# A change to a kernel

A Trainium2 kernel in raw Bass. Each change is traced through the code before it is run; then its result is given, and at the end why.

## The inputs

From the reference program:

~~~python
kernel_name = 'mk_flamingo_gated_d4_seqx_r8_d970b9'
~~~

The reference program's inputs, by name, type and shape:

~~~text
x: float32 [4, 256, 256]
ctx_512: float32 [4, 256, 64]
g_xattn: float32 [4]
g_ffn: float32 [4]
L0_xattn_Wq: float32 [64, 64]
L0_xattn_Wk: float32 [64, 64]
L0_xattn_gamma_raw: float32 []
L0_ffn_gate_w: float32 [16, 256]
L0_ffn_w13: float32 [16, 352, 256]
L0_ffn_w2: float32 [16, 256, 176]
L0_ffn_sw13: float32 [704, 256]
L0_ffn_sw2: float32 [256, 352]
L1_xattn_Wq: float32 [2048, 256]
L1_xattn_w_kc_q: float32 [16, 128, 192]
L1_xattn_w_kc_kv: float32 [16, 128, 64]
L1_xattn_W_qr: float32 [16, 192, 64]
L1_xattn_W_kr: float32 [16, 64, 64]
L1_xattn_Wo: float32 [256, 2048]
L1_ffn_w1: float32 [704, 256]
L1_ffn_w2: float32 [704, 256]
L1_ffn_w3: float32 [256, 704]
L2_xattn_Wc: float32 [256, 256]
L2_xattn_bc: float32 [256]
L2_ffn_W_base: float32 [256, 256]
L2_ffn_b_base: float32 [256]
L2_ffn_W_router: float32 [8, 256]
L2_ffn_A_w: float32 [8, 8, 256]
L2_ffn_B_w: float32 [8, 256, 8]
L3_xattn_Wq: float32 [256, 256]
L3_xattn_Wkv_expand: float32 [512, 64]
L3_xattn_Wout: float32 [256, 256]
L3_ffn_Wr: float32 [256, 8]
L3_ffn_br: float32 [8]
L3_ffn_Wd: float32 [8, 256, 16]
L3_ffn_bd: float32 [8, 16]
L3_ffn_Wu: float32 [8, 16, 256]
L3_ffn_bu: float32 [8, 256]
~~~

## The kernel

This version passes the check below. Parts that the changes do not touch are left out, as marked.

~~~python
from contextlib import ExitStack
import concourse.bass as bass
from concourse import mybir
F32 = mybir.dt.float32
BF16 = mybir.dt.bfloat16
ACT = mybir.ActivationFunctionType
ALU = mybir.AluOpType
AX = mybir.AxisListType.X
P = 128
NB = 4
S = 256
D = 256
TILES = NB * S // P
# ... lines 14 to 21 left out
PART = E0 + 1
H1 = 704
CH1 = -(-H1 // P)
E2, R2 = 8, 8
E3, R3 = 8, 16
LOW = -3.0e38
BONUS = 3.0 * (1.0 - 1.0 / 625.0)
KEY_HEADS = {"grouped": 4, "causal": NH}
ROWS = 6 * 16
ALL_ROWS = ROWS + 3
FOLD_AT = 3
# ... lines 33 to 46 stand in the diff
    projected = [(0, "q", b, 0), (1, "k", b, 0)] if phase == "causal" else []
    values = [(5 - t, "v", b, t) for t in range(2)]
# ... lines 49 to 54 stand in the diff
        return [(h % 2, "s", b, h) for h in (2 * n, 2 * n + 1)] if b < NB and 0 <= n < NH // 2 else []
    order = sum(front(phase, 0), [])
    for hp in range(NH // 2 + 1):
        if stacked:
# ... lines 59 to 64 left out
    if stacked:
        order += sum(front(phase, 1), [])
    for b in range(NB):
        ahead = b + 1 < NB
# ... lines 69 to 74 stand in the diff
            if stacked:
                order += scores(b + 1, hp - 1)
            if hp and (phase == "latent" or hp % 2 == 0):
                order.append((6, "o", b, hp - 1 if phase == "latent" else hp // 2 - 1))
            if not stacked:
                order += scores(b + 1, hp)
            elif ahead and hp < NH // 2:
# ... lines 82 to 89 stand in the diff
            order.append((7, "max", b + 1, 0))
            if not stacked:
                order.append((7, "turn", b + 1, 0))
# ... lines 93 to 98 stand in the diff
    for b in range(NB):
        order += [("router", b, 0), ("combine", b, 0)]
# ... lines 101 to 109 left out
    for phase in PHASES:
        if phase in ATTENTIONS:
# ... lines 112 to 117 left out
BANK_FILLS = all_fills()
def fills_before(phase, bank):
    for n, key in enumerate(BANK_FILLS[bank]):
        if key[0] in PHASES[PHASES.index(phase):]:
            return n
    return len(BANK_FILLS[bank])
def fill(phase, bank, b, k):
    return fills_before(phase, bank) + b * FILLS[phase][bank] + k + 1
def fill_at(phase, what, b, k=0):
    for bank, keys in BANK_FILLS.items():
        if (phase, what, b, k) in keys:
            return bank, keys.index((phase, what, b, k)) + 1
    raise KeyError((phase, what, b, k))
def build(nc, a, out):
    with ExitStack() as ctx:
        def sb(name, shape, dt=F32):
            return ctx.enter_context(nc.sbuf_tensor(name, shape, dt))
        def sem(name):
            return ctx.enter_context(nc.semaphore(name))
        PS = ctx.enter_context(nc.psum_tensor("PS", [P, 8, 512], F32))
        X = sb("X", [P, TILES, D])
        XN = sb("XN", [P, 2, D])
        XT = [sb(f"XT{p}", [P, 2, S]) for p in range(2)]
# ... lines 141 to 146 left out
        ident = sb("ident", [P, P])
        identb = sb("identb", [P, P], BF16)
        ones = sb("ones", [P, P])
        gates = sb("gates", [P, 9])
        TG = sb("TG", [P, 9])
# ... lines 152 to 163 left out
        NMAX = sb("NMAX", [P, 2])
        EX = sb("EX", [P, 2, 16])
        Z = sb("Z", [P, 2])
        RZ = sb("RZ", [P, 2])
        SC = sb("SC", [P, 2, 18])
        T8 = sb("T8", [P, 2, 8])
        REP = sb("REP", [P, 2, 18])
        CM = sb("CM", [P, 2, PART])
        SU = sb("SU", [P, 2])
# ... lines 173 to 181 left out
            def cut(parts, *shape):
                n = 1
                for x in shape:
                    n *= x
                v = flat[0:parts, at[0]:at[0] + n]
                at[0] += n
                assert at[0] <= flat.shape[1]
                if len(shape) == 2:
                    return v.rearrange("p (a b) -> p a b", a=shape[0])
                if len(shape) == 3:
                    return v.rearrange("p (a b c) -> p a b c", a=shape[0], b=shape[1])
                return v
            return cut
        arena = sb("arena", [P, 8992])
# ... lines 196 to 202 left out
        cut = areas(arena, 0)
# ... lines 204 to 206 left out
        NM = cut(P, 2, NH)
        NMT = cut(NH, S)
        RD = cut(P, 2, S)
        cut = areas(arena, 0)
# ... lines 211 to 216 stand in the diff
        qk0 = areas(W_d_flat, 0)(DC, 2, NB * S)
        mlp_w = sb("mlp_w", [P, 4 * H1 + CH1 * D])
        cut = areas(mlp_w, 0)
# ... lines 220 to 230 left out
        cut = areas(W_d_flat, 0)
# ... lines 232 to 234 left out
        cut = areas(mlp_w, 0)
        KS = [half(cut, ALL_ROWS, NH, S) for _ in range(2)]
        NM3, RM = sb("NM3", [NH, 3, S], BF16), sb("RM", [NH, S])
        cut = areas(W_g[:, :, :].rearrange("p a b -> p (a b)"), 0)
# ... lines 239 to 241 left out
        wb_2 = cut(P, 2, D)
        ra_2 = cut(P, 2, E2 + E2 * R2)
        bt_2 = cut(E2 * R2, D)
        biasb_2 = cut(1, D)
        cut = areas(W_u[:, :, :].rearrange("p a b -> p (a b)"), 0)
# ... lines 247 to 249 left out
        dr_3 = cut(P, 2, E3 * R3 + E3)
        bdr_3 = cut(1, E3 * R3 + E3)
        wu_3 = cut(E3 * R3, D)
        bu_3 = cut(E3, D)
# ... lines 254 to 258 left out
        cut = areas(mlp_w, 0)
# ... lines 260 to 263 left out
        HD = areas(arena, 0)(P, CH1, S)
        HW = sb("HW", [P, 2, P])
# ... lines 266 to 271 stand in the diff
        filled = [sem(f"bank_filled{k}") for k in range(8)]
        drained = [sem(f"bank_drained{k}") for k in range(8)]
        consts_set = sem("consts_set")
        ident_ready = sem("ident_ready")
        first_loaded = sem("first_loaded")
        fold_loaded = [sem(f"fold_loaded{n}") for n in range(2)]
        down_loaded = sem("down_loaded")
        router_loaded = sem("router_loaded")
        expert_loaded = [sem(f"expert_loaded{k}") for k in range(3)]
        rope_loaded = sem("rope_loaded")
        mlp_loaded = sem("mlp_loaded")
        late_loaded = sem("late_loaded")
# ... lines 284 to 286 left out
        gates_ready = sem("gates_ready")
        qk_filled, qk_copied = sem("qk_filled"), sem("qk_copied")
        sim_filled, sim_scaled, sg_ready = sem("sim_filled"), sem("sim_scaled"), sem("sg_ready")
        masked = sem("masked")
        graph_added = sem("graph_added")
        mv_ready, rstd_ready, xn_ready = sem("mv_ready"), sem("rstd_ready"), sem("xn_ready")
        nmax_ready, comb_ready = sem("nmax_ready"), sem("comb_ready")
        tanh_ready, h_used = sem("tanh_ready"), sem("h_used")
        kv_ready = sem("kv_ready")
        max_placed, max_split = sem("max_placed"), sem("max_split")
        parts_ready, ones_set = sem("parts_ready"), sem("ones_set")
        abs_ready, thr_ready, ternary_ready = sem("abs_ready"), sem("thr_ready"), sem("ternary_ready")
# ... lines 299 to 305 stand in the diff
                for p in range(2):
                    body(j * 2 + p, p, (j * 2 + 1) if p == 0 else (j * -2 + 2))
        def pre_no(phase, b):
            return PHASES.index(phase) * NB + b + 1
        N_FIRST = 5
        @block.sync
        def _(sp):
            xv = a["x"].rearrange("(t p) d -> p t d", p=P)
            sp.dma_start(ctxT[0:DC, :], a["ctxT"]).then_inc(first_loaded, 16)
            sp.dma_start(wqk0[:, :, :], a["wqk0"]).then_inc(first_loaded, 16)
            sp.dma_start(ident[:, :], a["ident"]).then_inc(first_loaded, 16)
            sp.dma_start(gates[:, :], a["gates"]).then_inc(first_loaded, 16)
# ... lines 318 to 359 left out
            def place_max(phase):
                for b in range(NB):
                    if phase == "latent":
                        bank, value = fill_at(phase, "max", b)
                        sp.wait_ge(drained[bank], value)
                        sp.dma_start(qT1[b % 2][DC:DC + 1, :, :], NMT).then_inc(max_placed, 16)
                        continue
                    sp.wait_ge(max_split, b + 1 + (NB if phase == "causal" else 0))
                    for part in range(3):
                        row = ROWS + part
                        sp.dma_start(QS[b % 2][row:row + 1, :, :], NM3[:, part, :]).then_inc(max_placed, 16)
            place_max("latent")
            sp.wait_ge(filled[6], fill("ternary", 6, NB - 1, 0))
            for p in range(2):
                sp.dma_start(KS[p][ROWS:ALL_ROWS, :, :], a["key_ones"]).then_inc(ones_set, 16)
            place_max("grouped")
# ... lines 376 to 382 stand in the diff
        @block.gpsimd
        def _(pool):
            def rstd(n, first=False):
                pool.wait_ge(mv_ready, n + 1)
                if not first:
                    pool.wait_ge(xn_ready, n)
                pool.tensor_tensor(RS[:, :], MV[:, :, 1], eps[:, :], ALU.add).then_inc(g_step, 1)
                pool.wait_ge(g_step, n + 1)
                pool.tensor_tensor(RS[:, :], RS[:, :], neg_half[:, :], ALU.pow).then_inc(rstd_ready, 1)
# ... lines 392 to 395 left out
            BASE = NB
            def prepare(phase):
                def body(b, p, nb):
                    rstd(pre_no(phase, b) + BASE)
                return body
# ... lines 401 to 432 left out
            for k, (w, c) in enumerate(((w12[:, 0:2, :], 0), (w12[:, 2:4, :], 1), (w3[:, 0:5, :], 2),
# ... lines 434 to 441 left out
                pool.wait_ge(ternary_ready, 3 * k + 2)
# ... lines 443 to 455 stand in the diff
            act.activation(TG[:, 0:8], gates[:, 0:8], ACT.Tanh)
            act.activation(TG[:, 8:9], gates[:, 8:9], ACT.Tanh, scale=0.5).then_inc(gates_ready, 1)
            act.activation(identb[:, :], ident[:, :], ACT.Copy).then_inc(ident_ready, 1)
            for k in range(2):
                act.wait_ge(qk_filled, k + 1)
                act.activation(qk0[:, k, :], PS[0:DC, 4 + 2 * k:6 + 2 * k, :].rearrange("p a b -> p (a b)"),
                               ACT.Copy).then_inc(qk_copied, 1)
# ... lines 463 to 471 left out
            def evacuate(phase, what, b, k, *copies):
                bank, value = fill_at(phase, what, b, k)
                act.wait_ge(filled[bank], value)
                for dst, src in copies:
                    last = act.activation(dst, src, ACT.Copy)
                last.then_inc(drained[bank], 1)
# ... lines 478 to 486 left out
            def xt_out(value, p):
                act.wait_ge(filled[7], value)
                act.activation(XT[p][:, :, :], PS[:, 7, :].rearrange("p (c s) -> p c s", c=2), ACT.Copy) \
                    .then_inc(drained[7], 1)
# ... lines 491 to 556 left out
            def ternary(b, p, nb):
                for k in range(CH1):
# ... lines 559 to 562 left out
                    else:
                        act.wait_ge(drained[(k + 1) % 3], fill("ternary", (k + 1) % 3, b, -1))
# ... lines 565 to 568 left out
            def values_out(phase, b):
                for t in range(2):
                    evacuate(phase, "v", b, t, (VB[b % 2][:, t, :], PS[:, 5 - t, :]))
            def stacks_out(phase, b, n):
                for bank, what, _, _ in stacks(phase, b, n):
# ... lines 574 to 579 stand in the diff
                    stacks_out(phase, 0, n)
                xt_out(fill_at(phase, "turn", 0)[1], 1)
                values_out(phase, 1)
                n = 512 if phase == "grouped" else 384
                for b in range(NB):
                    ahead = b < NB - 1
# ... lines 586 to 591 stand in the diff
                            act.wait_ge(filled[6], fill_at(phase, "o", b, g - 1)[1])
                        for e in range(2):
                            bank, value = fill_at(phase, "st", b, 2 * hp + e)
                            act.wait_ge(filled[bank], value)
                            act.activation(probs[:, s, e, 0:n], PS[:, bank, 0:n], ACT.Exp, scale=0.25) \
                                .then_inc(drained[bank], 1)
                        if ahead:
# ... lines 599 to 633 stand in the diff
            parts = [0]
            def part():
                k = parts[0] % 4
                parts[0] += 1
                dve.memset(carrier[:, k:k + 1], 0.0)
            def start(at_):
                done[0], done[1] = at_, 0
            def link(ins):
                ins.then_inc(v_step, 1)
                done[1] += 1
                dve.wait_ge(v_step, done[0] + done[1])
            def loop(name, body, count):
                base = v_total[0]
                def one(b, p, nb):
                    start(base + b * count)
                    body(b, p, nb)
                    assert done[1] == count, (name, done[1])
                pairs(dve, one)
                v_total[0] = base + NB * count
                start(v_total[0])
            v_total = [0]
            def stats(b):
                link(dve.bn_stats(BN[:, 0, :], X[:, b * 2, :]))
                link(dve.bn_stats(BN[:, 1, :], X[:, b * 2 + 1, :]))
                part()
                dve.bn_aggr(MV[:, 0, :], BN[:, 0, :])
                dve.bn_aggr(MV[:, 1, :], BN[:, 1, :]).then_inc(mv_ready, 1)
            def normalise(n, b, used):
                dve.wait_ge(rstd_ready, n + 1)
                if used is not None:
                    dve.wait_ge(filled[7], used)
                for i in range(2):
                    last = dve.tensor_scalar(XN[:, i, :], X[:, b * 2 + i, :], MV[:, i, 0:1], RS[:, i:i + 1],
                                             ALU.subtract, ALU.mult)
                last.then_inc(xn_ready, 1)
            def prepare_stats(phase, b, nb):
                stats(nb)
            def prepare_norm(phase, b, nb):
                normalise(pre_no(phase, b) + NB, nb, fill(phase, 7, b, -1))
            def add_residual(phase, b, k, gate):
                dve.wait_ge(filled[6], fill(phase, 6, b, k))
                xb = X[:, bass.ds(b * 2, 2), :]
                dve.scalar_tensor_tensor(xb, PS[:, 6, :].rearrange("p (a d) -> p a d", a=2), gate, xb,
                                         ALU.mult, ALU.add).then_inc(drained[6], 1)
                dve.wait_ge(drained[6], fill(phase, 6, b, k))
# ... lines 679 to 825 left out
            def sequence():
                start(v_total[0])
            def sequence_end():
                v_total[0] = done[0] + done[1]
                start(v_total[0])
            def prepare_next(phase, b, counted=False):
                nb = (b + 1) % NB
                if not counted:
# ... lines 834 to 840 stand in the diff
                xb = X[:, 2 * b:2 * b + 2, :]
                dve.scalar_tensor_tensor(xb, PS[:, bank, :].rearrange("p (a d) -> p a d", a=2), gate, xb,
                                         ALU.mult, ALU.add).then_inc(drained[bank], 1)
                dve.wait_ge(drained[bank], value)
            def maximum(phase, b, h):
# ... lines 846 to 849 left out
                if phase == "causal":
                    dve.tensor_reduce(NM[:, 0, h:h + 1], PS[:, bank, 0:P], AX, ALU.max, negate=True)
                    dve.tensor_reduce(NM[:, 1, h:h + 1], PS[:, bank, S:2 * S], AX, ALU.max,
                                      negate=True).then_inc(drained[bank], 1)
# ... lines 854 to 877 left out
            def ternary(b, p, nb):
# ... lines 879 to 920 left out
            def over_denominator(phase, b, g):
                bank, value = fill_at(phase, "den", b, g)
                dve.wait_ge(filled[bank], value)
# ... lines 924 to 929 stand in the diff
                prepare_next(phase, 0)
                for h in range(NH):
                    maximum(phase, 0, h)
                split_max(phase, 0)
# ... lines 934 to 949 stand in the diff
                    if b + 2 < NB:
                        split_operands(phase, b + 2)
                    over_denominator(phase, b, 3)
# ... lines 953 to 1030 stand in the diff
            pe.wait_ge(consts_set, 1)
            for k in range(8):
# ... lines 1033 to 1046 left out
            def begin(phase, what, b, k=0):
                bank, value = fill_at(phase, what, b, k)
                pe.wait_ge(drained[bank], value - 1)
                return bank
# ... lines 1051 to 1080 left out
            def turn(n, drain, value):
                pe.wait_ge(xn_ready, n + 1)
                if drain is not None:
                    pe.wait_ge(drained[7], drain)
                for c in range(2):
                    for i in range(2):
                        last = pe.transpose(PS[:, 7, c * S + i * P:c * S + (i + 1) * P],
                                            XN[:, i, c * P:(c + 1) * P], ident[:, :])
                last.then_inc(filled[7], 1)
            def prepare(phase, b):
                k = FILLS[phase][7] - 1
                turn(pre_no(phase, b) + NB, fill(phase, 7, b, k - 1), None)
            def free(phase, k, b, n):
                pe.wait_ge(drained[k], fill(phase, k, b, n - 1))
# ... lines 1095 to 1101 left out
            for b in range(NB):
# ... lines 1103 to 1128 left out
                def down(c):
# ... lines 1130 to 1134 left out
                    for f, e, f0, m in chunks(c):
                        for i in range(2):
                            last = mm(PS[:, 6, i * D:(i + 1) * D], H[0:m, c % 2, e, i * P:(i + 1) * P],
                                      W_d[0:m, f, :], start=f == 0 and i == 0, stop=f == CH0 - 1,
                                      skip_group_check=True)
# ... lines 1140 to 1171 left out
            def turned_max(phase, b):
# ... lines 1173 to 1175 left out
                bank = begin(phase, "max", b)
                for i in range(2):
                    last = pe.transpose(PS[0:NH, bank, i * P:(i + 1) * P], NM[:, i, :], ident[:, :])
# ... lines 1179 to 1185 stand in the diff
                else:
                    pe.wait_ge(drained[7], fill_at(phase, "turn", b - 1)[1])
# ... lines 1188 to 1279 left out
            def attention(phase):
# ... lines 1281 to 1348 left out
                def values(b, hp):
# ... lines 1350 to 1352 left out
                    for e in range(2):
# ... lines 1354 to 1357 left out
                        for t in range(2):
                            q0 = P if causal and t == 1 else 0
                            last = mm(PS[32 * j:32 * j + 32, 6, q0:S], VB[b % 2][:, t, h * 32:(h + 1) * 32],
                                      probs[:, s, e, t * S:t * S + S - q0], start=t == 0, stop=t == 1,
                                      skip_group_check=True)
                    last.then_inc(probs_used if s == 0 else filled[6], 1)
                def denominators(b, g):
                    bank, value = fill_at(phase, "o", b, g)
                    pe.wait_ge(drained[bank], value)
# ... lines 1367 to 1372 stand in the diff
                    if hp:
# ... lines 1374 to 1380 left out
                operands(1, "values")
# ... lines 1382 to 1387 stand in the diff
                    for hp in range(NH // 2 + 1):
# ... lines 1389 to 1397 left out
                        if ahead and hp < NH // 2:
# ... lines 1399 to 1406 stand in the diff
                        turned_max(phase, b + 1)
# ... lines 1408 to 1412 left out
                    for g in range(4):
                        pe.wait_ge(norm_ready, (b + (NB if causal else 0)) * 4 + g + 1)
                        for i in range(2):
# ... lines 1416 to 1477 stand in the diff
    import concourse.bacc as bacc
    from concourse.bass_utils import run_bass_kernel_spmd
    f32 = np.float32
# ... lines 1481 to 1536 left out
        for block, part in enumerate(pairings[keys]):
# ... lines 1538 to 1541 left out
    for name, w in (("wo_2", g["L2_xattn_Wc"]), ("wo_3", g["L3_xattn_Wout"])):
        o = np.zeros((NH, 32, D), f32)
        o[:, :16] = w.T.reshape(NH, 16, D)
        if name == "wo_2":
# ... lines 1546 to 1552 stand in the diff
    wd = g["L3_ffn_Wd"].transpose(1, 0, 2).reshape(D, E3 * R3)
    arrays["dr_3"] = chunked(np.concatenate([wd, g["L3_ffn_Wr"]], axis=1))
    arrays["bdr_3"] = np.concatenate([g["L3_ffn_bd"].reshape(-1), g["L3_ffn_br"]]).reshape(1, -1)
# ... lines 1556 to 1572 left out
~~~

## The check

Each version is built for the chip and then run in the instruction-level simulator with its race detector on. The run must end, and the outputs must be finite and agree with the reference within bounds. A version can fail by a data race, a semaphore race, a deadlock, NaN or inf, wrong values, a read of memory that it has not written, or a refusal by the build. The simulator fills memory that was never written with NaN and refuses most reads of bytes that still belong to an earlier tile.

## Change 1, to the kernel above

~~~diff
--- before.py
+++ after.py
@@ -33,14 +33,33 @@
 ROUNDS_AT = {1: (0, 1), 2: (2, 3), 3: (4, 5), 4: (6,), 5: (7,), 6: (8,), 7: (9,)}
 GRAPH_AT = 9
 TURN_AT = 11
-PHASES = ["moe", "latent", "ternary", "grouped", "lora", "causal", "adapter"]
+PHASES = ["moe", "latent", "ternary", "grouped", "causal"]
 ATTENTIONS = ("latent", "grouped", "causal")
 FILLS = {
     "moe": {0: 7, 1: 6, 2: 7, 3: 6, 4: 7, 5: 6, 6: 1},
     "ternary": {0: 2, 1: 2, 2: 2, 6: 1, 7: 1},
-    "lora": {0: 1, 1: 1, 6: 1, 7: 1},
-    "adapter": {0: 1, 1: 1, 6: 1, 7: 1},
 }
+def job(phase, b):
+    if phase == "grouped":
+        return ("lora", b - 1, b - 1) if b else None
+    return ("adapter", b - 1, NB + b - 1) if b else ("lora", NB - 1, NB - 1)
+def normalised():
+    order = []
+    for b in range(NB):
+        order += [("graph", b), ("moe", b)]
+    order += [("latent", b) for b in range(NB)] + [("ternary", b) for b in range(NB)] + [("grouped", 0)]
+    for phase in ("grouped", "causal"):
+        order.append((phase, 1))
+        for b in range(NB + (phase == "causal")):
+            if job(phase, b):
+                order.append(job(phase, b)[:2])
+            if b + 2 < NB:
+                order.append((phase, b + 2))
+            elif b + 2 == NB and phase == "grouped":
+                order.append(("causal", 0))
+    return order
+NORMALISED = normalised()
+JOB_TURN, JOB_DOWN, JOB_CHOICE, JOB_WEIGHTS, JOB_MIXED = 1, 2, 4, 5, 6
 def front(phase, b):
     if phase == "latent":
         return [], [(i % 2, "q", b, i) for i in range(NH // 2)]
@@ -49,6 +68,8 @@
     return values, projected
 def stacks(phase, b, n):
     return [(5, "qs", b, n)] + ([(4, "ks", b, n)] if n < KEY_HEADS[phase] // 2 else [])
+def turns_next(phase, b):
+    return b + 1 < NB and not (phase == "causal" and b + 2 == NB)
 def attention_fills(phase):
     stacked = phase != "latent"
     def scores(b, n):
@@ -69,6 +90,10 @@
         if ahead and not stacked:
             order += front(phase, b + 1)[1]
         for hp in range(NH // 2 + 1):
+            if stacked and job(phase, b) and hp == JOB_TURN:
+                order.append((7, "job_turn", b, 0))
+            if stacked and job(phase, b) and hp == JOB_DOWN:
+                order.append((7, "job_down", b, 0))
             if hp < NH // 2:
                 order += [(2 + h % 2, "st", b, h) for h in (2 * hp, 2 * hp + 1)] if stacked \
                     else [(2 + 2 * (hp % 2), "st", b, hp)]
@@ -82,8 +107,12 @@
                 order += stacks(phase, b + 1, hp)
             if stacked and hp in (3, 5):
                 order.append((7, "den", b, (hp - 3) // 2))
-            if stacked and ahead and hp == 7:
+            if stacked and job(phase, b) and hp == JOB_MIXED:
+                order.append((7, "job_mixed", b, 0))
+            if stacked and turns_next(phase, b) and hp == 7:
                 order.append((7, "turn", b + 1, 0))
+        if stacked and job(phase, b):
+            order.append((7, "job_y", b, 0))
         values, projected = front(phase, b + 2) if stacked and b + 2 < NB else ([], [])
         order += values
         if ahead:
@@ -93,6 +122,8 @@
         if stacked:
             order += [(7, "den", b, 2)] + projected + [(7, "den", b, 3)]
         order.append((6 if stacked else 7, "y", b, 0))
+    if phase == "causal":
+        order += [(7, "job_" + step, NB, 0) for step in ("turn", "down", "mixed", "y")]
     return order
 def moe_fills():
     order = [("fold", 0, k) for k in range(4)] + [("graph", 0, 0), ("turn", -1, 0)]
@@ -211,6 +242,7 @@
         VB = [cut(P, 2, 512) for _ in range(2)]
         cut = areas(arena, 4096 + 2048)
         OTN, OTR = cut(P, 4, S), cut(P, 4, S)
+        XJ = cut(P, 2, S)
         fold_b = sb("fold_b", [96, 4, 2, DC])
         fold_c = sb("fold_c", [P, 4, DC])
         wqk0 = sb("wqk0", [DC, 2, DC])
@@ -266,6 +298,7 @@
         HWT = sb("HWT", [P, S])
         WT = sb("WT", [E3, S])
         LG = sb("LG", [P, 2, 14])
+        LR = sb("LR", [P, 2, E3 * R3 + E3])
         ctxN = sb("ctxN", [P, TILES, DC])
         ctxNs = sb("ctxNs", [P, TILES, DC])
         r1, r2 = sb("r1", [P, 2 * DC]), sb("r2", [P, 2 * DC])
@@ -299,7 +332,7 @@
         tanh1_ready = sem("tanh1_ready")
         probs_used = sem("probs_used")
         norm_ready, divided = sem("norm_ready"), sem("divided")
-        exp_ready = sem("exp_ready")
+        exp_ready, weighted = sem("exp_ready"), sem("weighted")
         block = ctx.enter_context(nc.Block())
         def pairs(eng, body):
             with eng.Fori(0, NB // 2) as j:
@@ -376,7 +409,8 @@
             place_max("causal")
             ov = out.rearrange("(t p) d -> p t d", p=P)
             for b in range(NB):
-                sp.wait_ge(drained[6], fill("adapter", 6, b, 0))
+                bank, value = fill_at("causal", "job_y", b + 1)
+                sp.wait_ge(drained[bank], value)
                 sp.dma_start(ov[:, 2 * b:2 * b + 2, :], X[:, 2 * b:2 * b + 2, :]).then_inc(stored, 16)
             sp.wait_ge(stored, 16 * NB)
         LATE = 16 * 18
@@ -443,13 +477,8 @@
                 pool.tensor_tensor(wf, wf, less[0:parts, 0:n], ALU.subtract).then_inc(ternary_ready, 1)
                 pool.wait_ge(ternary_ready, 3 * k + 3)
             pairs(pool, prepare("ternary"))
-            for b in range(NB):
-                rstd(pre_no("grouped", b) + BASE)
-            pairs(pool, prepare("lora"))
-            for b in range(NB):
-                rstd(pre_no("causal", b) + BASE)
-            for b in range(NB - 1):
-                rstd(pre_no("adapter", b) + BASE)
+            for n in range(NORMALISED.index(("grouped", 1)), len(NORMALISED)):
+                rstd(n)
         @block.scalar
         def _(act):
             act.wait_ge(first_loaded, 16 * N_FIRST)
@@ -574,6 +603,19 @@
                     to = QS if what == "qs" else KS
                     evacuate(phase, what, b, n, (to[b % 2][0:ROWS, 2 * n:2 * n + 2, :], PS[0:ROWS, bank, :]
                                                  .rearrange("p (a s) -> p a s", a=2)))
+            def job_turned(phase, b):
+                evacuate(phase, "job_turn", b, 0, (XJ, PS[:, 7, :].rearrange("p (c s) -> p c s", c=2)))
+            def job_exp(phase, b):
+                act.wait_ge(nmax_ready, NB + job(phase, b)[2] + 1)
+                for i in range(2):
+                    last = act.activation(EX[:, i, 0:E3], LG[:, i, 0:E3], ACT.Exp, bias=NMAX[:, i:i + 1],
+                                          accum_out=Z[:, i:i + 1])
+                last.then_inc(exp_ready, 1)
+            def job_mixed(phase, b):
+                if job(phase, b)[0] == "lora":
+                    evacuate(phase, "job_mixed", b, 0, (HWT[0:E2 * R2, :], PS[0:E2 * R2, 7, 0:S]))
+                else:
+                    evacuate(phase, "job_mixed", b, 0, (HWT[:, :], PS[:, 7, 0:S]), (WT[:, :], PS[0:E3, 7, S:2 * S]))
             def attention(phase):
                 values_out(phase, 0)
                 for n in range(NH // 2):
@@ -586,6 +628,11 @@
                     half = 4 * b if phase == "grouped" else 4 * b + 4 * NB
                     for hp in range(NH // 2):
                         s, g = hp % 2, hp // 2
+                        if job(phase, b):
+                            if hp == JOB_TURN:
+                                job_turned(phase, b)
+                            if hp == JOB_DOWN + 1:
+                                job_exp(phase, b)
                         if g and s == 0:
                             act.wait_ge(probs_used, half + g)
                         elif g:
@@ -599,35 +646,18 @@
                             stacks_out(phase, b + 1, hp)
                         if s == 0 and g:
                             evacuate(phase, "o", b, g - 1, (OTR[:, g - 1, :], PS[:, 6, 0:S]))
-                        if ahead and hp == 7:
+                        if job(phase, b) and hp == JOB_MIXED:
+                            job_mixed(phase, b)
+                        if turns_next(phase, b) and hp == 7:
                             xt_out(fill_at(phase, "turn", b + 1)[1], b % 2)
                     evacuate(phase, "o", b, 3, (OTR[:, 3, :], PS[:, 6, 0:S]))
                     if b + 2 < NB:
                         values_out(phase, b + 2)
             attention("grouped")
-            def lora(b, p, nb):
-                act.wait_ge(nmax_ready, NB + b + 1)
-                for i in range(2):
-                    last = act.activation(EX[:, i, 0:E2], LG[:, i, 0:E2], ACT.Exp, bias=NMAX[:, i:i + 1])
-                last.then_inc(exp_ready, 1)
-                act.wait_ge(filled[1], fill("lora", 1, b, 0))
-                act.activation(HWT[0:E2 * R2, :], PS[0:E2 * R2, 1, 0:S], ACT.Copy).then_inc(drained[1], 1)
-                xt_out(fill("lora", 7, b, 0), 1 - p)
-            pairs(act, lora)
             attention("causal")
-            def adapter(b, p, nb):
-                act.wait_ge(nmax_ready, 2 * NB + b + 1)
-                for i in range(2):
-                    last = act.activation(EX[:, i, 0:E3], LG[:, i, 0:E3], ACT.Exp, bias=NMAX[:, i:i + 1],
-                                          accum_out=Z[:, i:i + 1])
-                last.then_inc(exp_ready, 1)
-                act.wait_ge(filled[1], fill("adapter", 1, b, 0))
-                act.activation(HWT[:, :], PS[:, 1, 0:S], ACT.Copy)
-                act.activation(WT[:, :], PS[0:E3, 1, S:2 * S], ACT.Copy).then_inc(drained[1], 1)
-                if b < NB - 1:
-                    xt_out(fill("adapter", 7, b, 0), 1 - p)
-            for b in range(NB):
-                adapter(b, b % 2, None)
+            job_turned("causal", NB)
+            job_exp("causal", NB)
+            job_mixed("causal", NB)
         @block.vector
         def _(dve):
             done = [0, 0]
@@ -834,7 +864,13 @@
                     stats(nb)
                 at_ = [n + 1 for n, key in enumerate(BANK_FILLS[7])
                        if key == (phase, "turn", b - 1, 0)] or [fills_before(phase, 7)]
-                normalise(pre_no(phase, b) + NB, nb, at_[0])
+                if phase == "latent":
+                    normalise(pre_no(phase, b) + NB, nb, at_[0])
+                    return
+                if b and job(phase, b - 1):
+                    at_ = [fill_at(phase, "job_turn", b - 1)[1]]
+                n = NORMALISED.index((phase, b + 1) if b + 1 < NB else ("causal", 0))
+                normalise(n, nb, at_[0])
             def output(phase, b, gate):
                 bank, value = fill_at(phase, "y", b)
                 dve.wait_ge(filled[bank], value)
@@ -924,6 +960,75 @@
                 dve.reciprocal(RD[:, g % 2, :], PS[:, bank, 0:S]).then_inc(drained[bank], 1)
                 dve.wait_ge(drained[bank], value)
                 dve.tensor_tensor(OTN[:, g, :], OTR[:, g, :], RD[:, g % 2, :], ALU.mult).then_inc(norm_ready, 1)
+            def job_norm(phase, b):
+                kind, of, _ = job(phase, b)
+                before = [n + 1 for n, key in enumerate(BANK_FILLS[7])
+                          if n < fill_at(phase, "job_turn", b)[1] and key[1] in ("turn", "job_turn")]
+                normalise(NORMALISED.index((kind, of)), of, before[-1] - (before[-1] == fill_at(
+                    phase, "job_turn", b)[1]))
+            def job_down(phase, b):
+                kind, _, number = job(phase, b)
+                bank, value = fill_at(phase, "job_down", b)
+                dve.wait_ge(filled[bank], value)
+                n = E2 * R2 + E2 if kind == "lora" else E3 * R3 + E3
+                dve.tensor_copy(LR[:, :, 0:n], PS[:, bank, 0:2 * n].rearrange("p (a n) -> p a n", a=2)) \
+                    .then_inc(drained[bank], 1)
+                dve.wait_ge(drained[bank], value)
+                link(dve.tensor_scalar(LG[:, :, 0:8], LR[:, :, n - 8:n], 0.0 if kind == "lora" else BONUS, None,
+                                       ALU.add))
+                dve.tensor_reduce(NMAX[:, :], LG[:, :, 0:8], AX, ALU.max, negate=True).then_inc(nmax_ready, 1)
+                dve.wait_ge(nmax_ready, NB + number + 1)
+            def job_choice(phase, b):
+                kind, _, number = job(phase, b)
+                dve.wait_ge(exp_ready, number + 1)
+                if kind == "adapter":
+                    link(dve.reciprocal(RZ[:, :], Z[:, :]))
+                    for i in range(2):
+                        last = dve.tensor_scalar(LG[:, i, 0:E3], EX[:, i, 0:E3], RZ[:, i:i + 1], None, ALU.mult)
+                    link(last)
+                for i in range(2):
+                    last = dve.max(T8[:, i, :], LG[:, i, 0:8])
+                link(last)
+                link(dve.memset(T8[:, :, 2:8], LOW))
+                for i in range(2):
+                    last = dve.match_replace(REP[:, i, 0:14], T8[:, i, :], LG[:, i, :],
+                                             -3.3e38 if kind == "lora" else 0.0)
+                link(last)
+                if kind == "lora":
+                    link(dve.tensor_tensor(SC[:, :, 0:8], LG[:, :, 0:8], REP[:, :, 0:8], ALU.not_equal))
+                    link(dve.tensor_tensor(SC[:, :, 0:8], SC[:, :, 0:8], EX[:, :, 0:8], ALU.mult))
+                else:
+                    link(dve.tensor_tensor(SC[:, :, 0:8], LG[:, :, 0:8], REP[:, :, 0:8], ALU.subtract))
+            def job_weights(phase, b):
+                kind = job(phase, b)[0]
+                link(dve.tensor_reduce(SU[:, :], SC[:, :, 0:8], AX, ALU.add))
+                link(dve.reciprocal(SU[:, :], SU[:, :]))
+                for i in range(2):
+                    last = dve.tensor_scalar(CM[:, i, 0:8], SC[:, i, 0:8], SU[:, i:i + 1],
+                                             2.0 if kind == "lora" else 1.0, ALU.mult, ALU.mult)
+                link(last)
+                for i in range(2):
+                    if kind == "lora":
+                        w = CM[:, i, 0:E2].unsqueeze(2).to_broadcast([P, E2, R2])
+                        last = dve.tensor_tensor(HW[:, i, 0:E2 * R2].rearrange("p (e r) -> p e r", e=E2),
+                                                 LR[:, i, 0:E2 * R2].rearrange("p (e r) -> p e r", e=E2), w,
+                                                 ALU.mult)
+                    else:
+                        w = CM[:, i, 0:E3].unsqueeze(2).to_broadcast([P, E3, R3])
+                        last = dve.scalar_tensor_tensor(HW[:, i, :].rearrange("p (e r) -> p e r", e=E3),
+                                                        LR[:, i, 0:E3 * R3].rearrange("p (e r) -> p e r", e=E3),
+                                                        0.0, w, ALU.max, ALU.mult)
+                last.then_inc(weighted, 1)
+            def job_output(phase, b):
+                kind, of, _ = job(phase, b)
+                bank, value = fill_at(phase, "job_y", b)
+                dve.wait_ge(filled[bank], value)
+                xb = X[:, 2 * of:2 * of + 2, :]
+                dve.scalar_tensor_tensor(xb, PS[:, bank, :].rearrange("p (a d) -> p a d", a=2),
+                                         TG[:, 6:7] if kind == "lora" else TG[:, 7:8], xb,
+                                         ALU.mult, ALU.add).then_inc(drained[bank], 1)
+                dve.wait_ge(drained[bank], value)
+            JOB_STEPS = {0: job_norm, JOB_DOWN: job_down, JOB_CHOICE: job_choice, JOB_WEIGHTS: job_weights}
             def attention(phase, gate):
                 sequence()
                 split_operands(phase, 0)
@@ -934,16 +1039,24 @@
                 split_operands(phase, 1)
                 for b in range(NB):
                     ahead = b < NB - 1
+                    work_on = JOB_STEPS if job(phase, b) else {}
+                    if work_on:
+                        stats(job(phase, b)[1])
                     for hp in range(NH // 2 + 1):
+                        if hp in work_on:
+                            work_on[hp](phase, b)
                         if ahead and hp:
                             maximum(phase, b + 1, 2 * hp - 2)
                             maximum(phase, b + 1, 2 * hp - 1)
+                        if turns_next(phase, b):
                             if hp == 4:
                                 stats((b + 2) % NB)
                             if hp == 6:
                                 prepare_next(phase, b + 1, True)
                         if hp in (3, 5):
                             over_denominator(phase, b, (hp - 3) // 2)
+                    if work_on:
+                        job_output(phase, b)
                     if ahead:
                         split_max(phase, b + 1)
                     over_denominator(phase, b, 2)
@@ -953,78 +1066,13 @@
                     output(phase, b, gate)
                 sequence_end()
             attention("grouped", TG[:, 2:3])
-            def top_two():
-                part()
-                for i in range(2):
-                    last = dve.max(T8[:, i, :], LG[:, i, 0:8])
-                link(last)
-            def lora(b, p, nb):
-                dve.wait_ge(filled[0], fill("lora", 0, b, 0))
-                n = E2 + E2 * R2
-                ps = PS[:, 0, 0:2 * n].rearrange("p (a n) -> p a n", a=2)
-                link(dve.tensor_copy(LG[:, :, 0:E2], ps[:, :, 0:E2]))
-                top_two()
-                dve.tensor_scalar(NMAX[:, :], T8[:, :, 0], -1.0, None, ALU.mult).then_inc(nmax_ready, 1)
-                dve.wait_ge(nmax_ready, NB + b + 1)
-                link(dve.memset(T8[:, :, 2:8], LOW))
-                part()
-                for i in range(2):
-                    last = dve.match_replace(REP[:, i, 0:14], T8[:, i, :], LG[:, i, :], -3.3e38)
-                link(last)
-                link(dve.tensor_tensor(SC[:, :, 0:E2], LG[:, :, 0:E2], REP[:, :, 0:E2], ALU.not_equal))
-                dve.wait_ge(exp_ready, b + 1)
-                link(dve.tensor_tensor(SC[:, :, 0:E2], SC[:, :, 0:E2], EX[:, :, 0:E2], ALU.mult))
-                link(dve.tensor_reduce(SU[:, :], SC[:, :, 0:E2], AX, ALU.add))
-                link(dve.reciprocal(SU[:, :], SU[:, :]))
-                for i in range(2):
-                    last = dve.tensor_scalar(CM[:, i, 0:E2], SC[:, i, 0:E2], SU[:, i:i + 1], 2.0,
-                                             ALU.mult, ALU.mult)
-                link(last)
-                for i in range(2):
-                    w = CM[:, i, 0:E2].unsqueeze(2).to_broadcast([P, E2, R2])
-                    last = dve.tensor_tensor(HW[:, i, 0:E2 * R2].rearrange("p (e r) -> p e r", e=E2),
-                                             ps[:, i, E2:n].rearrange("p (e r) -> p e r", e=E2), w, ALU.mult)
-                last.then_inc(drained[0], 1)
-                prepare_stats("lora", b, nb)
-                prepare_norm("lora", b, nb)
-                add_residual("lora", b, 0, TG[:, 6:7])
-            loop("lora", lora, 11)
             attention("causal", TG[:, 3:4])
-            for b in range(NB):
-                start(v_total[0])
-                dve.wait_ge(filled[0], fill("adapter", 0, b, 0))
-                n = E3 * R3 + E3
-                ps = PS[:, 0, 0:2 * n].rearrange("p (a n) -> p a n", a=2)
-                link(dve.tensor_scalar(LG[:, :, 0:E3], ps[:, :, E3 * R3:n], BONUS, None, ALU.add))
-                dve.tensor_reduce(NMAX[:, :], LG[:, :, 0:E3], AX, ALU.max, negate=True).then_inc(nmax_ready, 1)
-                dve.wait_ge(exp_ready, NB + b + 1)
-                link(dve.reciprocal(RZ[:, :], Z[:, :]))
-                for i in range(2):
-                    last = dve.tensor_scalar(LG[:, i, 0:E3], EX[:, i, 0:E3], RZ[:, i:i + 1], None, ALU.mult)
-                link(last)
-                top_two()
-                link(dve.memset(T8[:, :, 2:8], LOW))
-                part()
-                for i in range(2):
-                    last = dve.match_replace(REP[:, i, 0:14], T8[:, i, :], LG[:, i, :], 0.0)
-                link(last)
-                link(dve.tensor_tensor(SC[:, :, 0:E3], LG[:, :, 0:E3], REP[:, :, 0:E3], ALU.subtract))
-                link(dve.tensor_reduce(SU[:, :], SC[:, :, 0:E3], AX, ALU.add))
-                link(dve.reciprocal(SU[:, :], SU[:, :]))
-                for i in range(2):
-                    last = dve.tensor_scalar(CM[:, i, 0:E3], SC[:, i, 0:E3], SU[:, i:i + 1], None, ALU.mult)
-                link(last)
-                for i in range(2):
-                    w = CM[:, i, 0:E3].unsqueeze(2).to_broadcast([P, E3, R3])
-                    last = dve.scalar_tensor_tensor(HW[:, i, :].rearrange("p (e r) -> p e r", e=E3),
-                                                    ps[:, i, 0:E3 * R3].rearrange("p (e r) -> p e r", e=E3),
-                                                    0.0, w, ALU.max, ALU.mult)
-                last.then_inc(drained[0], 1)
-                if b < NB - 1:
-                    stats(b + 1)
-                    normalise(pre_no("adapter", b) + NB, b + 1, fill("adapter", 7, b, -1))
-                add_residual("adapter", b, 0, TG[:, 7:8])
-                v_total[0] += done[1]
+            sequence()
+            stats(NB - 1)
+            for step in sorted(JOB_STEPS):
+                JOB_STEPS[step]("causal", NB)
+            job_output("causal", NB)
+            sequence_end()
         @block.tensor
         def _(pe):
             mm = pe.matmul
@@ -1179,7 +1227,11 @@
                 last.then_inc(filled[bank], 1)
             def turned_next(phase, b):
                 bank, value = fill_at(phase, "turn", b)
-                turn(pre_no(phase, b) + NB, value - 1, None)
+                if phase == "latent":
+                    n = pre_no(phase, b) + NB
+                else:
+                    n = NORMALISED.index((phase, b + 1) if b + 1 < NB else ("causal", 0))
+                turn(n, value - 1, None)
             def xt_there(phase, b):
                 if b == 0:
                     pe.wait_ge(drained[7], fills_before(phase, 7))
@@ -1367,6 +1419,46 @@
                     bank = begin(phase, "den", b, g)
                     mm(PS[:, bank, 0:S], sel_den[:, :], OTR[:, g, :], start=True, stop=True) \
                         .then_inc(filled[bank], 1)
+                def job_turn(b):
+                    turn(NORMALISED.index(job(phase, b)[:2]), fill_at(phase, "job_turn", b)[1] - 1, None)
+                def job_down(b):
+                    lora = job(phase, b)[0] == "lora"
+                    bank = begin(phase, "job_down", b)
+                    n = E2 * R2 + E2 if lora else E3 * R3 + E3
+                    for i in range(2):
+                        y = PS[:, bank, i * n:(i + 1) * n]
+                        for c in range(2):
+                            last = mm(y, XJ[:, c, i * P:(i + 1) * P], (ra_2 if lora else dr_3)[:, c, :],
+                                      start=c == 0, stop=lora and c == 1)
+                        if not lora:
+                            last = mm(y, ones[0:1, :], bdr_3, start=False, stop=True)
+                    last.then_inc(filled[bank], 1)
+                def job_mixed(b):
+                    kind, _, number = job(phase, b)
+                    pe.wait_ge(weighted, number + 1)
+                    bank = begin(phase, "job_mixed", b)
+                    for i in range(2):
+                        last = pe.transpose(PS[:, bank, i * P:(i + 1) * P], HW[:, i, :], ident[:, :])
+                        if kind == "adapter":
+                            last = pe.transpose(PS[0:E3, bank, S + i * P:S + (i + 1) * P], CM[:, i, 0:E3],
+                                                ident[:, :])
+                    last.then_inc(filled[bank], 1)
+                def job_y(b):
+                    lora = job(phase, b)[0] == "lora"
+                    bank = begin(phase, "job_y", b)
+                    for i in range(2):
+                        y = PS[:, bank, i * D:(i + 1) * D]
+                        tokens = slice(i * P, (i + 1) * P)
+                        if lora:
+                            mm(y, HWT[0:E2 * R2, tokens], bt_2, start=True, stop=False)
+                            for c in range(2):
+                                mm(y, XJ[:, c, tokens], wb_2[:, c, :], start=False, stop=False)
+                            last = mm(y, ones[0:1, :], biasb_2, start=False, stop=True)
+                        else:
+                            mm(y, HWT[:, tokens], wu_3, start=True, stop=False)
+                            last = mm(y, WT[:, tokens], bu_3, start=False, stop=True)
+                    last.then_inc(filled[bank], 1)
+                job_steps = {JOB_TURN: job_turn, JOB_DOWN: job_down, JOB_MIXED: job_mixed}
                 operands(0, "values")
                 operands(0, "projected")
                 for hp in range(NH // 2 + 1):
@@ -1382,6 +1474,7 @@
                 operands(1, "projected")
                 for b in range(NB):
                     ahead = b < NB - 1
+                    work_on = job_steps if job(phase, b) else {}
                     before = NB + (3 * NB if causal else 0)
                     pe.wait_ge(max_placed, (b * 3 + before + 3) * 16)
                     pe.wait_ge(ones_set, 32)
@@ -1399,8 +1492,12 @@
                             stacked(b + 1, hp, "ks")
                         if hp in (3, 5):
                             denominators(b, (hp - 3) // 2)
-                        if ahead and hp == 7:
+                        if hp in work_on:
+                            work_on[hp](b)
+                        if turns_next(phase, b) and hp == 7:
                             turned_next(phase, b + 1)
+                    if work_on:
+                        job_y(b)
                     if b + 2 < NB:
                         operands(b + 2, "values")
                     if ahead:
@@ -1416,62 +1513,12 @@
                             last = mm(PS[:, bank, i * D:(i + 1) * D], OTN[:, g, i * P:(i + 1) * P], wo[:, g, :],
                                       start=g == 0 and i == 0, stop=g == 3, skip_group_check=True)
                     last.then_inc(filled[bank], 1)
+                if causal:
+                    for step in sorted(job_steps):
+                        job_steps[step](NB)
+                    job_y(NB)
             attention("grouped")
-            def lora(b, p, nb):
-                free("lora", 7, b, 0)
-                free("lora", 0, b, 0)
-                n = E2 + E2 * R2
-                for i in range(2):
-                    for c in range(2):
-                        last = mm(PS[:, 0, i * n:(i + 1) * n], XT[p][:, c, i * P:(i + 1) * P], ra_2[:, c, :],
-                                  start=c == 0, stop=c == 1)
-                last.then_inc(filled[0], 1)
-                free("lora", 6, b, 0)
-                for i in range(2):
-                    y = PS[:, 6, i * D:(i + 1) * D]
-                    for c in range(2):
-                        mm(y, XT[p][:, c, i * P:(i + 1) * P], wb_2[:, c, :], start=c == 0 and i == 0, stop=False,
-                           skip_group_check=True)
-                    mm(y, ones[0:1, :], biasb_2, start=False, stop=False, skip_group_check=True)
-                pe.wait_ge(drained[0], fill("lora", 0, b, 0))
-                free("lora", 1, b, 0)
-                for i in range(2):
-                    last = pe.transpose(PS[:, 1, i * P:(i + 1) * P], HW[:, i, :], ident[:, :])
-                last.then_inc(filled[1], 1)
-                prepare("lora", b)
-                pe.wait_ge(drained[1], fill("lora", 1, b, 0))
-                for i in range(2):
-                    last = mm(PS[:, 6, i * D:(i + 1) * D], HWT[0:E2 * R2, i * P:(i + 1) * P], bt_2,
-                              start=False, stop=True, skip_group_check=True)
-                last.then_inc(filled[6], 1)
-            pairs(pe, lora)
             attention("causal")
-            for b in range(NB):
-                p = b % 2
-                free("adapter", 7, b, 0)
-                free("adapter", 0, b, 0)
-                n = E3 * R3 + E3
-                for i in range(2):
-                    for c in range(2):
-                        mm(PS[:, 0, i * n:(i + 1) * n], XT[p][:, c, i * P:(i + 1) * P], dr_3[:, c, :],
-                           start=c == 0, stop=False)
-                    last = mm(PS[:, 0, i * n:(i + 1) * n], ones[0:1, :], bdr_3, start=False, stop=True)
-                last.then_inc(filled[0], 1)
-                pe.wait_ge(drained[0], fill("adapter", 0, b, 0))
-                free("adapter", 1, b, 0)
-                for i in range(2):
-                    pe.transpose(PS[:, 1, i * P:(i + 1) * P], HW[:, i, :], ident[:, :])
-                    last = pe.transpose(PS[0:E3, 1, S + i * P:S + (i + 1) * P], CM[:, i, 0:E3], ident[:, :])
-                last.then_inc(filled[1], 1)
-                if b < NB - 1:
-                    prepare("adapter", b)
-                pe.wait_ge(drained[1], fill("adapter", 1, b, 0))
-                free("adapter", 6, b, 0)
-                for i in range(2):
-                    y = PS[:, 6, i * D:(i + 1) * D]
-                    mm(y, HWT[:, i * P:(i + 1) * P], wu_3, start=True, stop=False)
-                    last = mm(y, WT[:, i * P:(i + 1) * P], bu_3, start=False, stop=True)
-                last.then_inc(filled[6], 1)
 def kernel(**inputs):
     import ml_dtypes
     import numpy as np
@@ -1546,7 +1593,7 @@
             o[0, 16] = g["L2_xattn_bc"]
         arrays[name] = chunked(o.reshape(512, D))
     arrays["wb_2"] = chunked(g["L2_ffn_W_base"].T)
-    ra = np.concatenate([g["L2_ffn_W_router"], g["L2_ffn_A_w"].reshape(-1, D)]).T
+    ra = np.concatenate([g["L2_ffn_A_w"].reshape(-1, D), g["L2_ffn_W_router"]]).T
     arrays["ra_2"] = chunked(ra)
     arrays["bt_2"] = g["L2_ffn_B_w"].transpose(0, 2, 1).reshape(E2 * R2, D)
     arrays["biasb_2"] = g["L2_ffn_b_base"].reshape(1, D)
~~~

### Trace

1. Hunks in order.
- `PHASES` drops lora and adapter. `job`, `NORMALISED`, `JOB_*` and `turns_next` are new.
- The stacked fill order gains bank 7 keys `job_turn`, `job_down`, `job_mixed`, `job_y`, and a `causal` tail with b = 4.
- `XJ` is cut from the arena. `LR` and the semaphore `weighted` are new.
- SP stores after `job_y`. Pool runs `rstd` in `NORMALISED` order.
- ACT gets `job_turned`, `job_exp`, `job_mixed`. DVE gets norm, down, choice, weights, output. PE gets turn, down, mixed, y.
- The old lora and adapter blocks go. The host swaps the columns of `ra`.

2. Normalisation order. Graph/moe take 0..7, latent 8..11, ternary 12..15, grouped 0 takes 16. Pool's ternary pairs run `pre_no("ternary", b) + BASE` = 13..16, so the new loop must start at 17, and `NORMALISED.index(("grouped", 1))` is 17. The rest is g2, lora0, g3, lora1, c0, lora2, c1, lora3, c2, adapter0, c3, adapter1, 2, 3. DVE calls `prepare_next(phase, 0)`, then per b the job's `stats` and `job_norm`, then `stats` at hp 4 and `prepare_next(phase, b + 1, True)` at hp 6. Grouped b=2 gives lora1 then ("causal", 0). Grouped b=3 gives only lora2, since `turns_next` is false. Causal b=2 and 3 give only adapters. The sequences agree, so `mv_ready`, `rstd_ready` and `xn_ready` count alike on all engines.

3. Is the data old enough? c0 is normalised in grouped b=2, and lora0 was added in grouped b=1. c1 follows lora1 (grouped b=2), c2 follows lora2 (grouped b=3), c3 in causal b=1 follows lora3 (causal b=0). Each `job_output` waits on its own `drained`, so the X reads that follow are ordered.

4. Reuse of `XN`, `MV` and `RS`. In `job_norm`, `before[-1]` is the value of `job_turn` itself, because n < value includes n = value-1; the subtraction gives value-1. Is the previous turn covered? Yes, it is an earlier bank 7 fill. For b≥1 the wait covers den 3 of b-1, already met by DVE. At hp 6 the wait is this b's `job_turn`. In grouped b=0 it is turn 0. Pool waits `xn_ready` ≥ n before rewriting `RS`, and DVE has waited for `rstd_ready` before `MV` is rewritten.

5. Bank 7 order. The list for a middle b reads job_turn(1), job_down(2), den0(3), den1(5), job_mixed(6), turn(7), job_y, max, den2, den3. PE issues the same: `denominators` at 3 and 5, `work_on` at 1, 2 and 6, turn at 7, `job_y` after the loop, then `turned_max`. The tail b=4 uses sorted steps 1, 2, 6 and then y, as listed. `begin` and `turn` wait for value-1 drained, so two drainers (ACT and DVE) never overlap in the bank. The omitted lines 59-64 hold the front; the new code does not alter them.

6. Could the engines block each other? ACT at hp 1 waits for job_turn before its exp. PE's visible work before that needs ACT's hp 0 exp and stacks, already issued. DVE at hp 2 waits for job_down before heads 2,3; PE then needs only heads 0,1 drained, done by DVE at hp 1. ACT at hp 3 waits for `nmax_ready`, produced by DVE at hp 2. DVE at hp 4 waits for `exp_ready`, ACT's first action at hp 3. PE at hp 6 waits for `weighted`, issued by DVE at hp 5 before den1. ACT's hp 6 drain precedes the turn at hp 7. DVE's heads 14,15 at hp 8 precede its `job_output` wait. No cycle shows. Lines 1389-1397, where PE orders scores and values, are partly omitted.

7. Counts by job: lora0 number 0, `nmax_ready` 5, `exp_ready` 1. lora3: 3, 8, 4. adapter0: 4, 9, 5. adapter3: 7, 12, 8. `weighted` needs number+1 and gets one increment per job. All are monotone with one producer each.

8. First writers. `XJ` is written by ACT at job_turn; `job_down` waits for exactly that drain. `HWT` and `WT` are written before the mixed drain, and `job_y` waits for value-1, which is mixed or the turn after it. Rewriting `XJ` for the next job waits for a PE fill after the last `job_y`; TensorE matmuls complete in program order, as the Trainium skill's tensor engine page states. `HW` is rewritten after DVE has waited for the prior `job_y`. Lora writes `HW` columns 0:64 and transposes 128; PSUM rows 64:128 are never copied, and the removed lora made the same full-width read with the same earlier writers.

9. Values. lora n=72, router at 64:72, matching the new `ra` order, and A at 0:64. Adapter n=136, router at 128:136. `job_down` uses 272 fp32 of the 512 in a bank. Each i ends its group before the next start, so clearing `has_written` bits loses no data. `job_y` adds HWT, base and bias for lora, HWT and WT for adapter. Selection: top two, the rest LOW; in columns 0:8 REP differs from LG only at those two; scaling by 2.0 or 1.0 as before.

10. `part()` is dropped before `dve.max` and `match_replace`. Does it carry an ordering? It only memsets a carrier column; each producer is followed by `link`, which waits on `v_step`. The semaphore wait is one of the cures that the Trainium skill's Vector page names for same-engine read-after-write. Whether the builder wants a carrier there is not shown.

11. Space. The arena cursor goes 6144 + 1024 + 1024 + 512 = 8704, under 8992. Other users of 8192:8704 are partly omitted (196-206, 211-214). `LR` adds 1088 bytes; the total cannot be formed. The lora and adapter weights sit in W_g and W_u. The removed blocks held no load wait, so none was lost, though use begins earlier, in grouped b=1.

12. X to DRAM: SP waits `drained[7]` at `job_y` b+1 for b=0..3, key 4 included in the tail. The causal XT banks: batch 0 in XT[0] from grouped turn 3, batch 1 in XT[1], batch 2 in XT[0], batch 3 in XT[1]. `xt_there` asks only for turns 0..2 and these exist.

13. Weighing: no fault follows from the printed lines. The riskiest new access is DVE's `XN` rewrite in `job_norm`, closed by the `filled[7]` wait on value-1. What remains is the omitted arena layout, the SBUF total and the missing carriers. The forecast is a pass.

Verdict before the run: it passes the check (chance of passing: 78 in 100).

### Result

The version failed with a data race.

~~~text
RaceCondition: Single-core race (core 0)
WRITE(arena) without proper synchronization with prior op WRITE(arena) which is DVE instruction #814, but this WRITE is only synchronized with DVE instructions through #813.
Prior Instruction I-3518 : DVE TensorReduce wait:S[bank_filled0]>=102 out=[dt.float32@arena_set+8192:[[8992, 128], [16, 2]]] in=[dt.float32@PS_set:[[4096, 128], [256, 2], [1, 256]]] op=AluOpType.max axis=AxisListType.X negate=True  update:S[bank_drained0]++1
Current Instruction I-1246 : ACT Activation wait:S[bank_filled7]>=60 out=[dt.float32@arena_set+8192:[[8992, 128], [1, 512]]] in=[dt.float32@PS_set+3584:[[4096, 128], [1, 512]], 0, 1, 0] func=ActivationFunctionType.Copy  update:S[bank_drained7]++1
~~~

## Trying a fix

Both writes start at `arena` column 8192. The prior one, DVE's `tensor_reduce`, steps by 16: it is `maximum` filling `NM[:, :, h]`. The current one is 512 columns of ACT's `Copy` in `job_turned`. `XJ = cut(P, 2, S)` set it off: the cursor starts at 6144, `OTN` and `OTR` take 2048, so `XJ` is 8192:8704. With `NM` placed at 8192 by the message, `NMT` starts at 8224 and `RD` fills 8480:8992. Waiting for DVE #814 would not help: `XJ` must survive from `job_turn` to `job_y`, while `maximum` and `over_denominator` write `NM` and `RD` in between. A repair needs 512 columns with no other live user. The printed arena has no such tail, so a separate tensor is the choice. `LR` already has its own storage.

~~~diff
--- before.py
+++ after.py
@@ -243,5 +243,5 @@
         cut = areas(arena, 4096 + 2048)
         OTN, OTR = cut(P, 4, S), cut(P, 4, S)
-        XJ = cut(P, 2, S)
+        XJ = sb("XJ", [P, 2, S])[:, :, :]
         fold_b = sb("fold_b", [96, 4, 2, DC])
         fold_c = sb("fold_c", [P, 4, DC])
~~~

`XJ` no longer shares bytes with `NM`, `NMT` or `RD`, and the full slice keeps it an access pattern, so `evacuate` and the matmuls need no edit. Its own reuse is ordered by `drained[7]` and by later bank 7 fills. The cost is 2048 bytes per partition above the 1088 of `LR`; the total is not printed, but the failing build had room for `LR`. A later hidden race, or the dropped `part()` calls, could still fail. Chance of passing: 77 in 100.

The patched version was refused by the build.

~~~text
AssertionError: ran out of SBUF while allocating tensor ctxNs (dt.float32[128, 8, 64]); need 2048B, have 1696B (base=227648, top=229344)
  line 1617, in kernel: build(nc, aps, out)
  line 303, in build: ctxNs = sb("ctxNs", [P, TILES, DC])
  line 165, in sb: return ctx.enter_context(nc.sbuf_tensor(name, shape, dt))
~~~

### A second try, on top of the first

The run shows that the first patch fell short: it was refused in allocation, before the race could be checked. The new 2048-byte `XJ` leaves 1696 bytes where `ctxNs` needs 2048, 352 too few, and `r1` and `r2` take 1024 more after it. With `XJ` in the arena and `LR` present, the build had fitted. So `XJ` must have bytes that are already allocated and dead from `attention("grouped")` on. The message gives `ctxNs` as 8 by 64 fp32, so `TILES * DC` is 512 columns; `ctxN` has the same shape, exactly the size of `XJ`. Its uses are left out; it is likely context data for the graph or latent work, over before `grouped`. ACT's wait on `filled[7]` follows PE's turn, which itself follows DVE's normalisation, so earlier readers there are ordered.

~~~diff
--- before.py
+++ after.py
@@ -243,5 +243,4 @@
         cut = areas(arena, 4096 + 2048)
         OTN, OTR = cut(P, 4, S), cut(P, 4, S)
-        XJ = sb("XJ", [P, 2, S])[:, :, :]
         fold_b = sb("fold_b", [96, 4, 2, DC])
         fold_c = sb("fold_c", [P, 4, DC])
@@ -302,4 +301,5 @@
         ctxN = sb("ctxN", [P, TILES, DC])
         ctxNs = sb("ctxNs", [P, TILES, DC])
+        XJ = areas(ctxN[:, :, :].rearrange("p t d -> p (t d)"), 0)(P, 2, S)
         r1, r2 = sb("r1", [P, 2 * DC]), sb("r2", [P, 2 * DC])
         filled = [sem(f"bank_filled{k}") for k in range(8)]
~~~

The space total returns to that of the version which built, and `XJ` overlaps neither `NM` nor `RD`. The cut takes all 512 columns of `ctxN`, so its assertion holds. The main risk is a left-out use of `ctxN` in `grouped` or `causal`, which would show as wrong values or a race. Faults behind the first race, in the job steps or the dropped `part()` calls, are also untested. A pass is likelier than not. Chance of passing: 70 in 100.

The patched version passed the check.

The pass confirms that `XJ` on `ctxN`'s bytes shows no race or wrong value in the checked run; the patched version was not run on a chip. It cures the overlap, adds no wait and keeps the change whole. It gives up free use of `ctxN` once the jobs begin. That `ctxN` is dead by then was a guess at left-out lines; the pass supports it, without showing which lines use `ctxN`.

## Why change 1 failed

The rule: two names cut from one arena must not share bytes while both are live; a wait orders two writes but cannot keep both values. The Trainium skill's architecture page calls unsynchronised engines sharing memory a real hazard, so a chip would be harmed too (not run). Before the change `OTR` ended where `NM` starts, and the lora and adapter blocks read `XT`, outside the arena.

The trace in hindsight. Step 11 went wrong: "Other users of 8192:8704 are partly omitted". The cuts `NM`, `NMT` and `RD = cut(P, 2, S)` are printed, in the same arena. Only their start is not, and it can be bounded: `o.reshape(512, D)` from `(NH, 32, D)` gives NH = 16, so the three take 800 columns, and `assert at[0] <= flat.shape[1]` puts the start at 8192 at the latest. That bound alone does not place them on `XJ`. But `over_denominator` uses `RD` together with `OTN` and `OTR`, so `RD` must lie outside 6144:8192, and then it either meets `XJ` or lies wholly below 6144. The message settles it by placing `NM` at 8192. Checking that 8704 fits below 8992 shows bounds and not disjointness. The step also listed lines 211-214 among the omitted ones, although the diff's hunk at 211 prints them.

Its doubt about the SBUF total was sound: `LR` fitted, but the first try's further 2048 bytes did not.

Step 8 ordered `XJ` against its own earlier and later uses and not against another name on its bytes. Step 13 accordingly named the `XN` rewrite as the riskiest access. Steps 2, 3, 5 and 7 agree with the printed code.

To carry over. When a buffer is cut from an arena that several cursors share, compute its range and compare it with every other cut live at that time; fitting inside the arena does not show that the cuts are disjoint. An arena that extends past one chain's printed end by exactly the length of another chain is evidence that the second chain starts there.
